# A change to a kernel

A Trainium2 kernel in raw Bass. Each change is traced through the code before it is run; then its result is given, and at the end why.

## The inputs

From the reference program:

~~~python
kernel_name = 'mk_seq_preln_d1_jaxref_r8_ea6a46'
_drawn_inputs = setup_inputs
def setup_inputs(seed: int=0):
    np.random.seed(seed)
    _w = jnp.asarray
    def _L0_attn_setup():
        import jax, jax.numpy as jnp
        import numpy as np
        NQ, NKV, HD, SW = (32, 8, 64, 64)
        QM = NQ // NKV
        def _rope_tables(L):
            inv_freq = (1.0 / 1024.0) ** jnp.linspace(0.0, 1.0, HD // 4)
            inv_freq = jnp.concatenate([inv_freq, jnp.zeros(HD // 4)])
            theta = jnp.arange(L, dtype=jnp.float32)[:, None] * inv_freq[None, :]
            return (jnp.cos(theta), jnp.sin(theta))
        def _apply_rope(x, cos, sin):
            x1, x2 = jnp.split(x, 2, axis=-1)
            return jnp.concatenate([x1 * cos + x2 * sin, -x1 * sin + x2 * cos], axis=-1)
        key = jax.random.key(seed)
        k1, k2, k3 = jax.random.split(key, 3)
        B, L, D = (1, 256, 256)
        x = jax.random.normal(k1, (B, L, D), jnp.float32)
        W_qkv = jax.random.normal(k2, (D, (NQ + 2 * NKV) * HD), jnp.float32) * 0.02
        W_out = jax.random.normal(k3, (NQ * HD, D), jnp.float32) * 0.02
        s = jnp.zeros((1, NKV, QM), jnp.float32)
        return {'x': x, 'W_qkv': W_qkv, 'W_out': W_out, 's': s}
    _L0_attn_in = _L0_attn_setup()
    def _L0_ffn_setup():
        import math
        import jax, jax.numpy as jnp
        import numpy as np
        NUM_EXPERTS = 8
        TOP_K = 2
        CAP_FACTOR = 1.25
        D_MODEL = 256
        D_HIDDEN = 1024
        B, S = (4, 256)
        key = jax.random.key(seed)
        ks = jax.random.split(key, 6)
        x = jax.random.normal(ks[0], (B, S, D_MODEL), dtype=jnp.float32)
        gating_w = jax.random.normal(ks[1], (D_MODEL, NUM_EXPERTS), dtype=jnp.float32) * (1.0 / math.sqrt(D_MODEL))
        w1 = jax.random.normal(ks[2], (NUM_EXPERTS, D_MODEL, D_HIDDEN), dtype=jnp.float32) * (1.0 / math.sqrt(D_MODEL))
        b1 = jnp.zeros((NUM_EXPERTS, D_HIDDEN), dtype=jnp.float32)
        w2 = jax.random.normal(ks[3], (NUM_EXPERTS, D_HIDDEN, D_MODEL), dtype=jnp.float32) * (1.0 / math.sqrt(D_HIDDEN))
        b2 = jnp.zeros((NUM_EXPERTS, D_MODEL), dtype=jnp.float32)
        return {'x': x, 'gating_w': gating_w, 'w1': w1, 'b1': b1, 'w2': w2, 'b2': b2}
    _L0_ffn_in = _L0_ffn_setup()
    _d = {'L0_attn_x': _L0_attn_in['x'], 'L0_attn_W_qkv': _L0_attn_in['W_qkv'], 'L0_attn_W_out': _L0_attn_in['W_out'], 'L0_attn_s': _L0_attn_in['s'], 'L0_ffn_gating_w': _L0_ffn_in['gating_w'], 'L0_ffn_w1': _L0_ffn_in['w1'], 'L0_ffn_b1': _L0_ffn_in['b1'], 'L0_ffn_w2': _L0_ffn_in['w2'], 'L0_ffn_b2': _L0_ffn_in['b2']}
    _x0 = _d['L0_attn_x']
    _d['L0_attn_x'] = jax.random.normal(jax.random.fold_in(jax.random.key(seed), 1), (4, 512, 256), dtype=_x0.dtype)
    del _x0
    return _d
def setup_inputs(seed=0):
    import zlib
    import numpy as np
    out = dict(_drawn_inputs(seed))
    spreads = {'L0_attn_s': (0.0, 0.1), 'L0_ffn_b1': (0.0, 0.1), 'L0_ffn_b2': (0.0, 0.1)}
    factors = {}
    for name, (base, spread) in spreads.items():
        noise = np.random.default_rng([zlib.crc32(name.encode()), seed]).standard_normal(out[name].shape)
        drawn = base * np.exp(spread * noise) if base else spread * noise
        out[name] = jnp.asarray(drawn.astype(out[name].dtype))
    for name, factor in factors.items():
        out[name] = (out[name] * factor).astype(out[name].dtype)
    return out
~~~

## The kernel

This version passes the check below. Parts that the changes do not touch are left out, as marked.

~~~python
from contextlib import ExitStack
import concourse.bass as bass
from concourse import mybir
from concourse.alu_op_type import AluOpType as ALU
F32 = mybir.dt.float32
F32R = mybir.dt.float32r
U32 = mybir.dt.uint32
ACT = mybir.ActivationFunctionType
AX = mybir.AxisListType.X
P = 128
B, L, D = 4, 512, 256
T = B * L
TILES = T // P
TPB = L // P
KC = D // P
NKV, QM, HD = 8, 4, 64
NQ = NKV * QM
GROUPS = B * NKV
BAND = 64
GW = QM * HD + 2 * HD
RH = HD // 4
PAIRS = QM // 2
UNITS = QM * TPB
E, HID, CAP, TOPK = 8, 1024, 640, 2
HC = HID // P
SLOTT = CAP // P
HALF = CAP // 2
EPS = 1e-5
SCALE = HD ** -0.5
MASKED = -3.0e38
NOWHERE = 1.0e6
ROW = D + 1 + E
RING = 6
BLK = 32
QUADS = P // BLK
BLOCKS = L // BLK
KV, Q01, Q23 = 0, 1, 2
CHUNKS = 3
def moe_layer(nc, x, w_qkv, w_out, sink, gate_w, w1, b1, w2, b2, rope, out):
    ctx = ExitStack()
    with ctx:
        slot_rows = nc.dram_tensor("slot_rows", (E * CAP, ROW), F32, kind="Internal").ap()
        v_rows = nc.dram_tensor("v_rows", (P, TPB * HD), F32, kind="Internal").ap()
        recip_rows = nc.dram_tensor("recip_rows", (P, BLK), F32, kind="Internal").ap()
        def sem(name):
            return ctx.enter_context(nc.semaphore(name))
        def sb(name, shape, dt=F32, c=ctx):
            return c.enter_context(nc.sbuf_tensor(name, shape, dt))
        banks = [ctx.enter_context(nc.psum_tensor(f"bank{i}", [P, 512], F32)) for i in range(8)]
        FFN2 = banks[3:8]
        PV, SCORE, PROJ = banks[0:4], banks[4:7], banks[7]
        SCORE_OF = [(1, 2), (0, 1), (2, 0), (1, 2), (0, 1), (2, 0), (1, 2), (1, 0)]
        LN_TILES = TILES - TPB
        x_sb = sb("x_sb", [P, TILES, D])
        identity = sb("identity", [P, P])
        stats = sb("stats", [P, LN_TILES, 6])
        mean_var = sb("mean_var", [P, LN_TILES, 2])
        var_eps = sb("var_eps", [P, LN_TILES])
        std = sb("std", [P, LN_TILES])
        rstd0 = sb("rstd0", [P, LN_TILES])
# ... lines 61 to 66 left out
        x2T = sb("x2T", [P, TPB * KC, P])
# ... lines 68 to 90 left out
        s_const = sem("s_const")
        s_x_in = [None] + [sem(f"s_x_in{b}") for b in range(1, B)]
        s_w_in = [sem(f"s_w_in{i}") for i in range(2)]
        s_w_hi = sem("s_w_hi")
        s_w_lo = sem("s_w_lo")
        s_v_out = sem("s_v_out")
        s_v_in = [sem(f"s_v_in{i}") for i in range(2)]
        s_recip_out = sem("s_recip_out")
        s_recip_in = sem("s_recip_in")
        s_wo_in = sem("s_wo_in")
        s_sink_in = sem("s_sink_in")
        s_small_in = sem("s_small_in")
        s_gate_in = sem("s_gate_in")
        s_bias_in = sem("s_bias_in")
        s_pool = sem("s_pool")
        s_pool2 = sem("s_pool2")
        s_ln = sem("s_ln")
        s_sink = sem("s_sink")
        s_denom = sem("s_denom")
        s_place = sem("s_place")
        s_route = sem("s_route")
        s_top = sem("s_top")
        s_var = sem("s_var")
        s_std = sem("s_std")
        s_log = sem("s_log")
        s_norm = sem("s_norm")
        s_norm_turned = sem("s_norm_turned")
        s_xT_hi = sem("s_xT_hi")
        s_xT_lo = sem("s_xT_lo")
        s_late = sem("s_late")
        s_turn = sem("s_turn")
# ... lines 122 to 147 left out
        s_zero_rows = sem("s_zero_rows")
# ... lines 149 to 198 left out
        wo_sb = sb("wo_sb", [P, NKV * 2, D], c=actx)
        xcur = [sb(f"xcur{i}", [P, 2, KC, L], F32R, c=actx) for i in range(2)]
        MASK_W = 2 * L - P
# ... lines 202 to 217 left out
        sink_exp = sb("sink_exp", [P, UNITS], c=actx)
# ... lines 219 to 223 left out
        ones, before = recip_wide[:, 0, 0:P], heads_sb[:, 0, 0:P]
# ... lines 225 to 245 left out
        AHEAD = {
# ... lines 247 to 249 left out
        def start_ahead(eng, name):
            for s in AHEAD[name]:
                eng.sem_inc(s, 1)
        def later(n):
            return not isinstance(n, int) or n > 0
        x_rows = x.rearrange("b (t p) d -> p (b t) d", p=P)
        out_rows = out.rearrange("b (t p) d -> p (b t) d", p=P)
        out_tokens = out.rearrange("b l d -> (b l) d")
        PROJ_PAIR_AT = {-16: 0, -14: 1}
        PROJ_AT = {-6: Q23}
        CHUNK_OUT_AT = {-14: (KV, Q01), -5: (Q23,)}
        TURN_V_AT, V_NEXT_AT = -8, -7
        ROT_AT = {1: Q23, -12: KV, -11: Q01}
        SPLIT_AT = -10
        PV_AT, at = {}, 0
        for n, blocks in [(20, 5), (22, 5), (24, 6)]:
            PV_AT[n] = range(at, at + blocks)
            at += blocks
        SINK_AT, DENOM_AT, RECIP_AT = 15, 16, 17
        HEADS_AT = 25
        Y_AT = {28: 0, 30: 1}
        Y_FIRST_OUT_AT, Y_OUT_AT, RESIDUAL_AT = 30, 31, 34
        ODD_ORDER = (1, 0)
        LAST_RESIDUAL_AT = {29: 0, 31: 1}
        def head_tile(n):
            return 2 * (n // 8) + n % 2, n // 2 % TPB
# ... lines 276 to 287 left out
                    if 0 <= done < B - 1:
                        route((g % NKV) * UNITS + n, done, False)
                    ahead(g * UNITS + n)
            for r in range(ROUTE_STEPS):
                route(r, B - 1, True)
        STATS_AT = {16 + 5: 1, 16 + 6: 3, 16 + 7: 0, 16 + 8: 2}
        VAR_AT, STD_AT, RSTD_AT = 16 + 10, 16 + 11, 16 + 12
        TURN_X_AT = 34
        X2T_AT = {35: (0, 1)}
        NORM2_AT = {37: 0, 38: 1, 40: 2, 42: 3}
        IDS_AT = 41
        LOGITS_AT, CENTRE_AT = 50, 51
        TOP_AT, SHIFT_AT, INDEX_AT, ONEHOT_AT, CHOSEN_AT = 52, 53, 53, 54, 55
        GATE_EXP_AT, GATE_SUM_AT, GATES_AT, TOP_SUM_AT, WEIGHTS_AT = 56, 57, 58, 59, 60
        COUNT_AT = 66
        PLACE_AT, PICK_AT, SLOT_AT, INDICES_AT = 67, 68, 69, 70
        SCATTER_AT = {75: 0, 76: 1, 78: 2, 91: 3, 92: 4, 94: 5, 107: 6, 108: 7}
        ROUTE_STEPS = 112
        def mean_part_of(eng):
            return eng.tensor_tensor(mean_part[:, :, :], mean_var[:, 0:TPB, 0].unsqueeze(2).broadcast_to([P, TPB, E]),
                                     gate_cols[:, :].unsqueeze(1).broadcast_to([P, TPB, E]), ALU.mult)
        def scale_logits(eng):
            return eng.tensor_tensor(logits[:, :, :], logits[:, :, :],
                                     rstd[:, 0:TPB].unsqueeze(2).broadcast_to([P, TPB, E]), ALU.mult)
        def shift_logits(eng):
            return eng.tensor_tensor(gates[:, :, :], logits[:, :, :],
                                     top_val[:, :, 0].unsqueeze(2).broadcast_to([P, TPB, E]), ALU.subtract)
        def mark_chosen(eng):
            return eng.tensor_tensor(chosen[:, :, :], onehot[:, :, 0, :],
                                     onehot[:, :, 1, :], ALU.add)
        def scale_gates(eng):
            return eng.tensor_tensor(gates[:, :, :], gates[:, :, :],
                                     gate_sum[:, :].unsqueeze(2).broadcast_to([P, TPB, E]), ALU.mult)
        def gates_of_chosen(eng):
            return eng.tensor_tensor(top_gates[:, :, :], gates[:, :, :], chosen[:, :, :].bitcast(F32), ALU.mult)
        def weights_of(eng):
            return eng.tensor_tensor(xn2[:, :, D + 1:ROW], gates[:, :, :],
                                     top_sum[:, :].unsqueeze(2).broadcast_to([P, TPB, E]), ALU.mult)
        def pick(eng):
            return eng.tensor_tensor(picked[:, :, :, :], onehot[:, :, :, :],
                                     prefix[:, :, :].unsqueeze(2).broadcast_to([P, TPB, TOPK, E]), ALU.mult)
        LATE_STATS_AT = {(b - 1) * UNITS + 3 + 2 * t: (b - 1) * TPB + t for b in range(1, B) for t in range(TPB)}
        LATE_VAR_AT, LATE_STD_AT, LATE_RSTD_AT = 2 * UNITS + 10, 2 * UNITS + 10, 2 * UNITS + 11
        LATE_PERIODS = [3, 4, 5, 6, 7, 8, 12, 13, 15, 16, 20, 21]
        LATE_NORM_AT = {p * UNITS + 2: i for i, p in enumerate(LATE_PERIODS)}
        LATE_TURN_AT = {p * UNITS + 4: i for i, p in enumerate(LATE_PERIODS)}
        LATE_HI_AT = {p * UNITS + 6: i for i, p in enumerate(LATE_PERIODS)}
        LATE_LO_AT = {p * UNITS + 7: i for i, p in enumerate(LATE_PERIODS)}
        def xT_part(n, part):
            b, t = divmod(n, TPB)
            return xcur[b % 2][:, part, :, t * P:(t + 1) * P]
        NORM_BANKS = banks[0:4]
        def norm_bank(n):
            return NORM_BANKS[n] if n < TPB else PROJ
        def chunk_bank(c):
            return PV[3] if c == KV else PROJ
        def turned_bank(half, last):
            return PV[2 + half] if last else PV[1 + half]
        def count_bank(last):
            return PV[3] if last else PV[1]
        def chunk_cols(c):
            return slice(QM * HD, GW) if c == KV else slice((c - Q01) * P, (c - Q01) * P + P)
        block = ctx.enter_context(nc.Block())
        @block.sync
        def _(sp):
            for t in range(TPB):
                sp.dma_start(x_sb[:, t, :], x_rows[:, t, :]).then_inc(s_tile_in[t], 16)
            QW, KW = NQ * HD, NKV * HD
            w_rows = w_qkv.rearrange("(c p) n -> p c n", p=P)
            def load_w(g, j):
                if later(g - 1):
                    sp.wait_ge(s_w_lo, g - 1)
                k = g % NKV
                sp.dma_start(w_raw[j][:, :, 0:QM * HD],
                             w_rows[:, :, bass.ds(k * (QM * HD), QM * HD)]).then_inc(s_w_in[j], 16)
                sp.dma_start(w_raw[j][:, :, QM * HD:QM * HD + HD],
                             w_rows[:, :, bass.ds(k * HD + QW, HD)]).then_inc(s_w_in[j], 16)
                sp.dma_start(w_raw[j][:, :, QM * HD + HD:GW],
                             w_rows[:, :, bass.ds(k * HD + (QW + KW), HD)]).then_inc(s_w_in[j], 16)
            def swap_halves(g, c):
                q = g * CHUNKS + c
                sp.wait_ge(s_chunk_out, q + 1)
                for base in (0,) if c == KV else (0, HD):
                    for to, of in ((0, HD // 2), (HD // 2, 0)):
                        sp.dma_start(swap_sb[c][base + to:base + to + RH, :],
                                     chunk_sb[c][base + of:base + of + RH, :]).then_inc(s_swapped[c], 16)
            def k_twice(g, j):
                sp.wait_ge(s_rot, g * CHUNKS + 1)
                sp.dma_start(qk_st[j][HD:P, PAIRS, :], qk_st[j][0:HD, PAIRS, :]).then_inc(s_k_twice, 16)
            def v_out(g):
                sp.wait_ge(s_v_next, g + 1)
                if g > 0:
                    sp.wait_ge(s_v_in[(g - 1) % 2], ((g - 1) // 2 + 1) * (16 * QUADS))
                sp.dma_start(v_rows, v_next[:, :, :].rearrange("p t d -> p (t d)")).then_inc(s_v_out, 16)
            def v_in(g, j):
                sp.wait_ge(s_v_out, g * 16 + 16)
                if later(g - 1):
                    sp.wait_ge(s_pv, g - 1 + 1)
                for a in range(QUADS):
                    sp.dma_start(v_quads[j][a * BLK:(a + 1) * BLK, :, :],
                                 v_rows.rearrange("(c j) n -> j c n", j=BLK)).then_inc(s_v_in[j], 16)
            def load_x(b):
                sp.dma_start(x_sb[:, b * TPB:(b + 1) * TPB, :],
                             x_rows[:, b * TPB:(b + 1) * TPB, :]).then_inc(s_x_in[b], 16)
            def load_wo(k):
                for p in range(PAIRS):
                    sp.dma_start(wo_sb[p * HD:(p + 1) * HD, 2 * k:2 * k + 2, :],
                                 w_out.rearrange("(k m d) n -> d k m n", m=QM, d=HD)[:, k, 2 * p:2 * p + 2, :]
                                 ).then_inc(s_wo_in, 16)
            def recip_out(g):
                sp.wait_ge(s_recip, g + 1)
                if g > 0:
                    sp.wait_ge(s_recip_in, g * 32)
                sp.dma_start(recip_rows, recip_t[:, :]).then_inc(s_recip_out, 16)
            def recip_spread(g):
                sp.wait_ge(s_recip_out, g * 16 + 16)
                if later(2 * g):
                    sp.wait_ge(s_heads, 2 * g + 1)
                for p in range(PAIRS):
                    sp.dma_start(recip_wide[p * HD:(p + 1) * HD, :, :].rearrange("p a (c i) -> p a c i", i=BLK),
                                 recip_rows.rearrange("(x a c) i -> x a c i", x=1, a=QUADS)[:, :, p * 8:p * 8 + 8, :]
                                 .broadcast_to([HD, QUADS, 8, BLK])).then_inc(s_recip_in, 16)
            load_w(0, 0)
            sp.dma_start(rope_sb[:, :, :], rope).then_inc(s_small_in, 16)
            sp.dma_start(sink_all[:, :], sink.rearrange("a k m -> a (k m)").partition_broadcast(P)
                         .rearrange("p a n -> p (a n)")).then_inc(s_sink_in, 16)
            sp.dma_start(gate_sb[:, :, :], gate_w.rearrange("(c p) e -> p c e", p=P)).then_inc(s_gate_in, 16)
            load_w(1, 1)
            v_out(0)
            v_in(0, 0)
            swap_halves(0, Q23)
            load_x(1)
            load_w(2, 0)
            def zero_rows(e):
                sp.dma_start(slot_rows[e * CAP:(e + 1) * CAP, :].rearrange("(p j) d -> p j d", p=P),
                             x2T[:, 0:KC + 1, :].rearrange("p c d -> p (c d)")[:, 0:ROW].unsqueeze(1)
                             .broadcast_to([P, CAP // P, ROW])).then_inc(s_zero_rows, 16)
            def out_init(b):
                sp.wait_ge(s_residual, (b + 1) * 2 * NKV)
                sp.dma_start(out_rows[:, b * TPB:(b + 1) * TPB, :],
                             x_sb[:, b * TPB:(b + 1) * TPB, :]).then_inc(s_out_init, 16)
            for g in range(GROUPS - 1):
                if g > 0:
# ... lines 431 to 434 left out
                k_twice(g + 1, (g + 1) % 2)
                if g + 3 < GROUPS:
                    load_w(g + 3, (g + 3) % 2)
                v_out(g + 1)
                v_in(g + 1, (g + 1) % 2)
                swap_halves(g + 1, Q23)
                if g < NKV:
                    load_wo(g)
                if g + 2 < B:
                    load_x(g + 2)
                if g < E:
                    zero_rows(g)
                if g % NKV == 1 and g > NKV:
                    out_init(g // NKV - 1)
            sp.wait_ge(s_proj, GROUPS * CHUNKS)
            sp.dma_start(w1_raw[:, :, :], w1[0].rearrange("(c p) n -> p c n", p=P)).then_inc(s_w1_in, 16)
            sp.dma_start(w2_raw[:, :, :], w2[0].rearrange("(c p) n -> p c n", p=P)).then_inc(s_w2_in, 16)
            recip_out(GROUPS - 2)
# ... lines 453 to 461 left out
            def slots_in(e):
                if e > 1:
                    sp.wait_ge(s_added, (e - 1) * SLOTT * 16)
                sp.dma_start(slots[e % 2][:, :, :], slot_rows[e * CAP:(e + 1) * CAP, :]
                             .rearrange("(p j) d -> p j d", j=SLOTT)).then_inc(s_slots_in[e % 2], 16)
# ... lines 467 to 477 left out
        def _(pool):
            steps = [0]
            def own(ins):
                steps[0] += 1
                ins.then_inc(s_pool, 1)
                pool.wait_ge(s_pool, steps[0])
            own(nc.gpsimd.memset(identity[:, :], 0.0))
            nc.gpsimd.affine_select(out=identity[:, :], in_=identity[:, :], compare_op=ALU.not_equal, fill=1.0,
                                    base=0, pattern=[[-1, P]], channel_multiplier=1).then_inc(s_const, 1)
            for buf in swap_sb:
                nc.gpsimd.memset(buf[:, :], 0.0)
            own(nc.gpsimd.memset(x2T[:, 0:KC + 1, :], 0.0))
            nc.gpsimd.memset(x2T[:, KC, 0:1].bitcast(U32), int(NOWHERE)).then_inc(s_const, 1)
            def split(g, j, half):
                pool.wait_ge(s_w_in[j], half * 48 + 48)
                if later(g - 1):
                    pool.wait_ge(s_proj, (g - 1) * CHUNKS)
                nc.gpsimd.tensor_copy(w_hi[j][:, :, :], w_raw[j][:, :, :]).then_inc(s_w_hi, 1)
                pool.wait_ge(s_w_hi, g + 1)
                if g == 0:
                    pool.wait_ge(s_norm, TPB)
                nc.gpsimd.tensor_tensor(w_lo[j][:, :, :], w_raw[j][:, :, :], w_hi[j][:, :, :].bitcast(F32),
                                        ALU.subtract).then_inc(s_w_lo, 1)
            pool.wait_ge(s_const, 2)
            for a in range(QUADS):
                own(nc.gpsimd.iota(mask[a * BLK:(a + 1) * BLK, :].rearrange("p (t c j) -> p t c j", c=QUADS, j=BLK),
# ... lines 504 to 515 left out
            pool.wait_ge(s_pool2, 3)
            nc.gpsimd.tensor_copy(before_r[:, :], before[:, :]).then_inc(s_const, 1)
            split(0, 0, 0)
            before_group = steps[0]
            ROT_STEPS = 2
            def rotate(g, j, c):
                q = g * CHUNKS + c
                rows = slice(0, HD) if c == KV else slice(0, P)
                pool.wait_ge(s_chunk_out, q + 1)
                pool.wait_ge(s_swapped[c], g * 32 if c == KV else g * 64 if c == Q01 else (g + 1) * 64)
                if c == KV and g > 1:
                    pool.wait_ge(s_scores, (g - 1) * UNITS)
# ... lines 528 to 532 left out
                if q == Q23:
                    pool.wait_ge(s_rot, Q23)
                nc.gpsimd.tensor_tensor(qk_st[j][rows, PAIRS if c == KV else c - Q01, :], straight, swapped,
                                        ALU.add).then_inc(s_rot, 1)
            pool.wait_ge(s_small_in, 16)
            def pool_step(n, g, j):
# ... lines 539 to 543 left out
                if n == SINK_AT:
                    pool.wait_ge(s_neg_max, g * UNITS + UNITS)
                    nc.gpsimd.tensor_tensor(
                        sink_arg[:, :].rearrange("p (c t h) -> p c t h", c=PAIRS, h=2),
                        neg_max[j][:, :].rearrange("p (c t h) -> p c t h", c=PAIRS, h=2),
                        sink_all[:, (g % NKV) * QM:(g % NKV + 1) * QM].rearrange("p (c h) -> p c h", h=2).unsqueeze(2)
                        .broadcast_to([P, PAIRS, TPB, 2]), ALU.add).then_inc(s_sink_arg, 1)
                if n == DENOM_AT:
                    pool.wait_ge(s_probs, g * UNITS + UNITS)
                    pool.wait_ge(s_sink_exp, g + 1)
                    if later(g):
                        pool.wait_ge(s_recip, g)
                    nc.gpsimd.tensor_tensor(denom[:, :], sums[j][:, :], sink_exp[:, :], ALU.add).then_inc(s_denom, 1)
                if n == RESIDUAL_AT and g < GROUPS - 1:
                    for i, odd in enumerate(ODD_ORDER):
# ... lines 559 to 564 left out
            def pool_route(r, b, last):
# ... lines 566 to 570 left out
                if r in SCATTER_AT:
                    c = SCATTER_AT[r]
                    if c == 0:
                        pool.wait_ge(s_routed, b + 1)
                        pool.wait_ge(s_zero_rows, 16 * E)
                        pool.wait_ge(s_ids, b + 1)
                        pool.wait_ge(s_weights, b + 1)
                    if c % TOPK == 0:
                        pool.wait_ge(s_norm2, b * TPB + c // TOPK + 1)
                    nc.gpsimd.indirect_dma_start(
                        slot_rows, bass.IndirectOffsetOnAxis(ap=scatter_idx[:, c:c + 1], axis=0),
                        xn2[:, c // TOPK, :], None, bounds_check=E * CAP - 1, oob_is_err=False).then_inc(s_scattered, 16)
            split(1, 1, 0)
            all_periods(pool, pool_step, pool_route, lambda m: None)
            def add_rows(e):
                pool.wait_ge(s_out_init, 16 * B)
                if e > 0:
                    pool.wait_ge(s_added, e * SLOTT * 16)
                for s in range(SLOTT):
                    pool.wait_ge(s_weighted, e * SLOTT + s + 1)
                    nc.gpsimd.indirect_dma_start(
                        out_tokens, bass.IndirectOffsetOnAxis(ap=slots[e % 2][:, s, D:D + 1].bitcast(U32), axis=0),
                        expert_sb[:, s, :], None, bounds_check=T - 1, oob_is_err=False,
                        compute_op=ALU.add).then_inc(s_added, 16)
# ... lines 595 to 603 left out
                if e > 0:
                    add_rows(e - 1)
            add_rows(E - 1)
            pool.wait_ge(s_added, E * SLOTT * 16)
        @block.scalar
        def _(act):
            def inverse_root(n, tiles):
                nc.scalar.activation(std[:, 0:tiles], var_eps[:, 0:tiles], ACT.Ln).then_inc(s_log, 1)
                act.wait_ge(s_log, n + 1)
                nc.scalar.activation(rstd0[:, 0:tiles], std[:, 0:tiles], ACT.Exp, scale=-0.5).then_inc(s_std, 1)
            def root(n):
                act.wait_ge(s_var, n + 1)
                inverse_root(n, (TPB, LN_TILES)[n])
            def norm_hi(n):
                act.wait_ge(s_norm_turned, n + 1)
                if n // TPB > 1:
                    act.wait_ge(s_proj, (n // TPB - 1) * NKV * CHUNKS)
                nc.scalar.activation(xT_part(n, 0), norm_bank(n)[:, 0:D].rearrange("p (c q) -> p c q", c=KC),
                                     ACT.Copy).then_inc(s_xT_hi, 1)
            def chunk_out(g, c):
                q = g * CHUNKS + c
                act.wait_ge(s_proj, q + 1 if g == 0 or c == Q23 else g * CHUNKS + 2)
                if g > 0:
                    act.wait_ge(s_rot, q - CHUNKS + 1)
                if c == Q23:
                    act.wait_ge(s_v_turned, g + 1)
                nc.scalar.activation(chunk_sb[c][:, :].rearrange("p (c a i) -> p a c i", a=QUADS, i=BLK),
                                     chunk_bank(c)[:, :].rearrange("p (a c i) -> p a c i", a=QUADS, i=BLK),
                                     ACT.Copy).then_inc(s_chunk_out, 1)
            def v_copy(g):
                act.wait_ge(s_v_turned, g + 1)
                if g > 0:
                    act.wait_ge(s_v_out, g * 16)
                nc.scalar.activation(v_next[:, :, :], PROJ[:, 0:TPB * HD].rearrange("p (c d) -> p c d", d=HD),
                                     ACT.Copy).then_inc(s_v_next, 1)
            def act_step(n, g, j):
                if n in CHUNK_OUT_AT:
                    for c in CHUNK_OUT_AT[n]:
                        chunk_out(g, c)
                if n == V_NEXT_AT:
                    v_copy(g)
                if 0 <= n < UNITS:
                    act.wait_ge(s_neg_max, g * UNITS + n + 1)
                    nc.scalar.activation(probs[(g * UNITS + n) % RING][:, :], probs[(g * UNITS + n) % RING][:, :], ACT.Exp,
                                         bias=neg_max[j][:, n:n + 1], scale=-1.0,
                                         accum_out=sums[j][:, n:n + 1]).then_inc(s_probs, 1)
                if n == Y_FIRST_OUT_AT and g < GROUPS - 1:
                    act.wait_ge(s_y_high, 2 * g + 2)
                    if later(g):
                        act.wait_ge(s_residual, 2 * g - 1)
                    nc.scalar.activation(y_sb[1][:, 1, :], PV[3][:, 0:D], ACT.Copy).then_inc(s_y_first_out, 1)
                if n == Y_OUT_AT and g < GROUPS - 1:
                    act.wait_ge(s_y, 2 * g + 2 + 1)
                    nc.scalar.activation(y_sb[1][:, 0, :], PV[1][:, 0:D], ACT.Copy).then_inc(s_y_out, 1)
                    if later(g):
                        act.wait_ge(s_residual, 2 * g)
                    for second in range(2):
                        ins = nc.scalar.activation(y_sb[0][:, second, :], PV[2 * second][:, 0:D], ACT.Copy)
                    ins.then_inc(s_y_out, 1)
                if n == SINK_AT:
                    act.wait_ge(s_sink_arg, g + 1)
                    if later(g):
                        act.wait_ge(s_denom, g)
                    nc.scalar.activation(sink_exp[:, :], sink_arg[:, :], ACT.Exp).then_inc(s_sink_exp, 1)
            root(0)
            for n in range(TPB):
                norm_hi(n)
            chunk_out(0, KV)
            chunk_out(0, Q01)
            v_copy(0)
            chunk_out(0, Q23)
            def act_ahead(m):
                if m == LATE_STD_AT:
                    root(1)
                if m in LATE_NORM_AT:
                    i = LATE_NORM_AT[m]
                    act.wait_ge(s_late, 1)
                    act.wait_ge(s_v_out, (LATE_PERIODS[i] + 1) * 16)
                    nc.scalar.activation(xn1, x_sb[:, TPB + i, :], ACT.Identity,
                                         bias=bias_late[:, i:i + 1], scale=rstd_late[:, i:i + 1]).then_inc(s_norm, 1)
                if m in LATE_HI_AT:
                    norm_hi(TPB + LATE_HI_AT[m])
            X2T_LAST = max(X2T_AT)
            def norm2(b, t):
                if t == 0:
                    act.wait_ge(s_rstd, b + 1)
                    if later(b):
                        act.wait_ge(s_scattered, b * (16 * TPB * TOPK))
                nc.scalar.activation(xn2[:, t, 0:D], x_sb[:, b * TPB + t, :], ACT.Identity,
                                     bias=norm_bias[:, t:t + 1], scale=rstd[:, t:t + 1]).then_inc(s_norm2, 1)
            def act_route(r, b, last):
                if r == (X2T_LAST + 1 if last else STD_AT):
                    act.wait_ge(s_var, b + 3)
                    inverse_root(b + 2, TPB)
                if r in X2T_AT:
                    act.wait_ge(s_zero_rows, 16 * E)
                    for half in X2T_AT[r]:
                        act.wait_ge(s_x_turned, b * 2 + half + 1)
                        nc.scalar.activation(x2T[:, half * 4:half * 4 + 4, :],
                                             turned_bank(half, last)[:, :].rearrange("p (c q) -> p c q", c=4),
                                             ACT.Copy).then_inc(s_x2T, 1)
                if r in NORM2_AT and not last:
                    norm2(b, NORM2_AT[r])
                if r == GATE_EXP_AT:
                    act.wait_ge(s_shifted, b + 1)
                    nc.scalar.activation(gates[:, :, :], gates[:, :, :], ACT.Exp).then_inc(s_gate_exp, 1)
                    if last:
                        for t in range(TPB):
                            norm2(b, t)
# ... lines 713 to 718 left out
            def w1_split(e):
                act.wait_ge(s_w1_in, e * 16 + 16)
                if later(e):
                    act.wait_ge(s_hidden, e * HC)
                nc.scalar.activation(w1_hi[:, :, :], w1_raw[:, :, :], ACT.Copy).then_inc(s_w1_hi, 1)
            def w2_split(e):
                act.wait_ge(s_w2_in, e * 16 + 16)
                if e > 1:
                    act.wait_ge(s_expert, (e - 1) * SLOTT)
                nc.scalar.activation(w2_hi[e % 2][:, :, :], w2_raw[:, :, :], ACT.Copy).then_inc(s_w2_hi, 1)
            def slots_split(e):
                for c in range(3):
                    act.wait_ge(s_slots_turned, e * 3 + (c + 1))
                    n0, n1 = c * 512, min(KC * CAP, c * 512 + 512)
                    nc.scalar.activation(slots_hi[:, n0:n1], banks[c][:, 0:n1 - n0],
                                         ACT.Copy).then_inc(s_slots_hi, 1)
            def relus(e):
                for c in range(HC):
                    n = e * HC + c
                    act.wait_ge(s_hidden, n + 1)
                    if later(n - 1):
                        act.wait_ge(s_hidden_lo, n - 1)
                    for half in range(2):
                        ins = nc.scalar.activation(hidden[c % 2][:, half * HALF:(half + 1) * HALF],
                                                   banks[4 + 2 * (c % 2) + half][:, 0:HALF], ACT.Relu,
                                                   bias=b1_sb[:, e, c:c + 1])
                    ins.then_inc(s_relu, 1)
            def weigh(e):
                for s in range(SLOTT):
                    act.wait_ge(s_expert_sb, e * SLOTT + s + 1)
                    nc.scalar.activation(expert_sb[:, s, :], expert_sb[:, s, :], ACT.Copy,
                                         scale=slots[e % 2][:, s, D + 1 + e:D + 2 + e]).then_inc(s_weighted, 1)
            w1_split(0)
            w2_split(0)
# ... lines 753 to 761 left out
        def _(dve):
            start_ahead(dve, "dve")
            ln_steps, route_steps = [0], [0]
            def ln(ins):
                ln_steps[0] += 1
                ins.then_inc(s_ln, 1)
                dve.wait_ge(s_ln, ln_steps[0])
            def var_of(tiles):
                nc.vector.tensor_scalar(var_eps[:, 0:tiles], mean_var[:, 0:tiles, 1], EPS, None, ALU.add).then_inc(s_var, 1)
            def rstd_of(n, tiles):
                dve.wait_ge(s_std, n + 1)
                ln(nc.vector.tensor_tensor(newton[:, 0:tiles], rstd0[:, 0:tiles], rstd0[:, 0:tiles], ALU.mult))
                ln(nc.vector.tensor_tensor(newton[:, 0:tiles], newton[:, 0:tiles], var_eps[:, 0:tiles], ALU.mult))
                ln(nc.vector.tensor_scalar(newton[:, 0:tiles], newton[:, 0:tiles], -0.5, 1.5, ALU.mult, ALU.add))
                ln(nc.vector.tensor_tensor(rstd[:, 0:tiles], rstd0[:, 0:tiles], newton[:, 0:tiles], ALU.mult))
            def layernorm(n, first, tiles):
                for t in range(tiles):
                    dve.wait_ge(s_tile_in[t], 16)
                    ln(nc.vector.bn_stats(stats[:, t, :], x_sb[:, first + t, :]))
                    ln(nc.vector.bn_aggr(mean_var[:, t, :], stats[:, t, :]))
                var_of(tiles)
                rstd_of(n, tiles)
            def normalise(n, t):
                nc.vector.tensor_scalar(xn2[:, n % TPB, 0:D], x_sb[:, n, :], mean_var[:, t, 0:1],
                                        rstd[:, t:t + 1], ALU.subtract, ALU.mult).then_inc(s_norm, 1)
            def norm_lo(n):
                dve.wait_ge(s_xT_hi, n + 1)
                nc.vector.tensor_tensor(xT_part(n, 1), norm_bank(n)[:, 0:D].rearrange("p (c q) -> p c q", c=KC),
                                        xT_part(n, 0).bitcast(F32), ALU.subtract).then_inc(s_xT_lo, 1)
            def dve_step(n, g, j):
                if 0 <= n < UNITS:
                    U = g * UNITS + n
                    h, t = head_tile(n)
                    dve.wait_ge(s_scores, U + 1)
                    nc.vector.tensor_tensor_reduce(
                        probs[(g * UNITS + n) % RING][:, :], SCORE[SCORE_OF[n // 2][n % 2]][:, :], mask[:, L - P - t * P:2 * L - P - t * P], -SCALE,
                        sink_neg[:, (g % NKV) * QM + h:(g % NKV) * QM + h + 1], ALU.add, ALU.min, neg_max[j][:, n:n + 1]).then_inc(s_neg_max, 1)
                u = n - 3
                if 0 <= u < UNITS and u % 2 == 0:
# ... lines 801 to 871 left out
                def step(ins):
                    route_steps[0] += 1
                    ins.then_inc(s_route, 1)
                    dve.wait_ge(s_route, route_steps[0])
# ... lines 876 to 977 left out
            def dve_ahead(m):
                if m in LATE_STATS_AT:
                    i = LATE_STATS_AT[m]
                    dve.wait_ge(s_x_in[1 + i // TPB], 16)
                    ln(nc.vector.bn_stats(stats[:, i, :], x_sb[:, TPB + i, :]))
                    ln(nc.vector.bn_aggr(mean_var[:, i, :], stats[:, i, :]))
# ... lines 984 to 993 left out
            def slots_split(e):
                for c in range(3):
                    n0, n1 = c * 512, min(KC * CAP, c * 512 + 512)
                    dve.wait_ge(s_slots_hi, e * 3 + (c + 1))
                    nc.vector.tensor_tensor(slots_lo[:, n0:n1], banks[c][:, 0:n1 - n0],
                                            slots_hi[:, n0:n1].bitcast(F32), ALU.subtract).then_inc(s_slots_lo, 1)
            def hidden_split(e):
                if later(e):
                    dve.wait_ge(s_expert, e * SLOTT)
                for c in range(HC):
                    n = e * HC + c
                    dve.wait_ge(s_relu, n + 1)
                    nc.vector.tensor_copy(hidden_hi[:, c, :], hidden[c % 2][:, :]).then_inc(s_hidden_hi, 1)
                    dve.wait_ge(s_hidden_hi, n + 1)
                    nc.vector.tensor_tensor(hidden_lo[:, c, :], hidden[c % 2][:, :],
                                            hidden_hi[:, c, :].bitcast(F32), ALU.subtract).then_inc(s_hidden_lo, 1)
            def rows_out(e):
                if later(e):
                    dve.wait_ge(s_added, e * SLOTT * 16)
                for s in range(SLOTT):
                    dve.wait_ge(s_expert, e * SLOTT + (s + 1))
                    nc.vector.tensor_tensor(expert_sb[:, s, :], FFN2[s][:, 0:D],
                                            b2_sb[:, e, :], ALU.add).then_inc(s_expert_sb, 1)
# ... lines 1017 to 1024 left out
        def _(pe):
            start_ahead(pe, "pe")
            pe.wait_ge(s_const, 2)
            def turn_norm(n):
                pe.wait_ge(s_norm, n + 1)
                for kc in range(KC):
                    ins = nc.tensor.transpose(norm_bank(n)[:, kc * P:(kc + 1) * P],
                                              xn2[:, n, kc * P:(kc + 1) * P] if n < TPB else xn1[:, kc * P:(kc + 1) * P],
                                              identity[:, :])
                ins.then_inc(s_norm_turned, 1)
            def pe_ahead(m):
                if m in LATE_TURN_AT:
                    pe.wait_ge(s_chunk_out, (m // UNITS + 1) * CHUNKS + Q01 + 1)
                    turn_norm(TPB + LATE_TURN_AT[m])
            def project(g, j, c):
                q = g * CHUNKS + c
                if c == KV:
                    pe.wait_ge(s_w_lo, g + 1)
                    pe.wait_ge(s_xT_lo, (g // NKV + 1) * TPB)
                if c == Q23:
                    pe.wait_ge(s_v_next, g + 1)
                for kc in range(KC):
                    for m, (part, w) in enumerate([(0, w_hi[j]), (1, w_hi[j]), (0, w_lo[j])]):
                        ins = nc.tensor.matmul(chunk_bank(c)[:, :], w[:, kc, chunk_cols(c)], xcur[g // NKV % 2][:, part, kc, :],
                                               start=(kc == 0 and m == 0), stop=(kc == KC - 1 and m == 2))
                ins.then_inc(s_proj, 1)
# ... lines 1051 to 1069 left out
            def turn_v(g):
                pe.wait_ge(s_chunk_out, g * CHUNKS + Q01 + 1)
                if g - 1 in LATE_PERIODS:
                    pe.wait_ge(s_xT_lo, TPB + LATE_PERIODS.index(g - 1) + 1)
                for c in range(TPB):
                    ins = nc.tensor.transpose(PROJ[:, c * HD:(c + 1) * HD],
                                              chunk_sb[KV][HD:P, c * P:(c + 1) * P],
                                              identity[HD:P, HD:P])
                ins.then_inc(s_v_turned, 1)
            def pe_step(n, g, j):
                if 0 <= n < UNITS and n % 2 == 0:
                    h, t = head_tile(n)
                    U = g * UNITS + n
                    if n == 0:
                        pe.wait_ge(s_rot, g * CHUNKS + Q01 + 1)
                        pe.wait_ge(s_k_twice, g * 16 + 16)
                    if n == UNITS // 2:
                        pe.wait_ge(s_rot, g * CHUNKS + Q23 + 1)
                    if later(U - 1):
                        pe.wait_ge(s_neg_max, U - 1)
                    for hh in range(2):
                        half = slice(hh * HD, (hh + 1) * HD)
                        nc.tensor.matmul(SCORE[SCORE_OF[n // 2][hh]][:, :], qk_st[j][half, h // 2, t * P:(t + 1) * P],
                                         qk_st[j][half, PAIRS, :], start=True, stop=True).then_inc(s_scores, 1)
                if n in PV_AT:
                    if PV_AT[n][0] == 0:
# ... lines 1096 to 1099 left out
                        if g + 2 < GROUPS:
                            pe.wait_ge(s_chunk_out, (g + 2) * CHUNKS + KV + 1)
                        if g % NKV == 1 and g > NKV:
                            pe.wait_ge(s_x2T, 2 * (g // NKV))
# ... lines 1104 to 1120 left out
                if n in PROJ_AT:
                    project(g, j, PROJ_AT[n])
                if n in Y_AT:
                    half = Y_AT[n]
                    pe.wait_ge(s_heads, 2 * g + (half if g == GROUPS - 1 else 1) + 1 + 1)
                    if g < NKV and half == 0:
                        pe.wait_ge(s_wo_in, (g + 1) * (16 * PAIRS))
                    if g == GROUPS - 1:
                        for a in (2 * half, 2 * half + 1):
                            for h in range(2):
                                ins = nc.tensor.matmul(
                                    PV[half][:, (a % 2) * D:(a % 2 + 1) * D], heads_sb[:, a, h * P:(h + 1) * P],
                                    wo_sb[:, (g % NKV) * 2 + h, :], start=(h == 0), stop=(h == 1))
# ... lines 1134 to 1157 left out
            pe.wait_ge(s_gate_in, 16)
            pe.wait_ge(s_const, 3)
            pe.wait_ge(s_xT_lo, TPB)
            for kc in range(KC):
# ... lines 1162 to 1208 left out
            pe.wait_ge(s_place, B)
            nc.tensor.transpose(PV[3][:, 0:E * HC], b1_rows[:, :], identity[0:E * HC, 0:E * HC]).then_inc(s_b1_turned, 1)
            def turn_slots(e):
                pe.wait_ge(s_slots_in[e % 2], (e // 2) * 16 + 16)
                if later(e):
                    pe.wait_ge(s_slots_lo, e * 3)
                    pe.wait_ge(s_hidden, e * HC)
                for m in range(KC * SLOTT):
                    kc, s = divmod(m, SLOTT)
                    ins = nc.tensor.transpose(banks[m // 4][:, (m % 4) * P:(m % 4 + 1) * P],
                                              slots[e % 2][:, s, kc * P:(kc + 1) * P], identity[:, :])
                    if m % 4 == 3 or m == KC * SLOTT - 1:
                        ins.then_inc(s_slots_turned, 1)
# ... lines 1222 to 1239 left out
            def to_rows(e):
                pe.wait_ge(s_w2_lo, e + 1)
                W2X = [(hidden_hi, w2_hi[e % 2]), (hidden_hi, w2_lo[e % 2]), (hidden_lo, w2_hi[e % 2])]
                for s in range(SLOTT):
                    for c in range(HC):
                        if s == 0:
                            pe.wait_ge(s_hidden_lo, e * HC + (c + 1))
                        for m, (a, w) in enumerate(W2X):
                            ins = nc.tensor.matmul(FFN2[s][:, 0:D], a[:, c, s * P:(s + 1) * P], w[:, c, :],
                                                   start=(c == 0 and m == 0), stop=(c == HC - 1 and m == 2))
                    ins.then_inc(s_expert, 1)
# ... lines 1251 to 1270 left out
_INS = ["L0_attn_x", "L0_attn_W_qkv", "L0_attn_W_out", "L0_attn_s", "L0_ffn_gating_w",
        "L0_ffn_w1", "L0_ffn_b1", "L0_ffn_w2", "L0_ffn_b2"]
def kernel(**inputs):
# ... lines 1274 to 1278 left out
    for name in _INS:
        a = np.ascontiguousarray(inputs[name])
        arrays[f"in_{name}"] = a
        args.append(nc.dram_tensor(f"in_{name}", a.shape, F32, kind="ExternalInput").ap())
    arrays["rope"] = rope_tables()
    args.append(nc.dram_tensor("rope", arrays["rope"].shape, F32, kind="ExternalInput").ap())
    args.append(nc.dram_tensor("out", (B, L, D), F32, kind="ExternalOutput").ap())
# ... lines 1286 to 1289 left out
~~~

## The check

Each version is built for the chip and then run in the instruction-level simulator with its race detector on. The run must end, and the outputs must be finite and agree with the reference within bounds. A version can fail by a data race, a semaphore race, a deadlock, NaN or inf, wrong values, a read of memory that it has not written, or a refusal by the build. The simulator fills memory that was never written with NaN and refuses most reads of bytes that still belong to an earlier tile.

## Change 1, to the kernel above

~~~diff
--- before.py
+++ after.py
@@ -97,7 +97,7 @@
         s_v_in = [sem(f"s_v_in{i}") for i in range(2)]
         s_recip_out = sem("s_recip_out")
         s_recip_in = sem("s_recip_in")
-        s_wo_in = sem("s_wo_in")
+        s_wo_in = [sem(f"s_wo_in{i}") for i in range(2)]
         s_sink_in = sem("s_sink_in")
         s_small_in = sem("s_small_in")
         s_gate_in = sem("s_gate_in")
@@ -112,7 +112,6 @@
         s_top = sem("s_top")
         s_var = sem("s_var")
         s_std = sem("s_std")
-        s_log = sem("s_log")
         s_norm = sem("s_norm")
         s_norm_turned = sem("s_norm_turned")
         s_xT_hi = sem("s_xT_hi")
@@ -257,7 +256,7 @@
         out_tokens = out.rearrange("b l d -> (b l) d")
         PROJ_PAIR_AT = {-16: 0, -14: 1}
         PROJ_AT = {-6: Q23}
-        CHUNK_OUT_AT = {-14: (KV, Q01), -5: (Q23,)}
+        CHUNK_OUT_AT = {-15: KV, -14: Q01, -5: Q23}
         TURN_V_AT, V_NEXT_AT = -8, -7
         ROT_AT = {1: Q23, -12: KV, -11: Q01}
         SPLIT_AT = -10
@@ -291,10 +290,10 @@
             for r in range(ROUTE_STEPS):
                 route(r, B - 1, True)
         STATS_AT = {16 + 5: 1, 16 + 6: 3, 16 + 7: 0, 16 + 8: 2}
-        VAR_AT, STD_AT, RSTD_AT = 16 + 10, 16 + 11, 16 + 12
+        VAR_AT, STD_AT, RSTD_AT = 16 + 10, 32 + 7, 32 + 11
         TURN_X_AT = 34
         X2T_AT = {35: (0, 1)}
-        NORM2_AT = {37: 0, 38: 1, 40: 2, 42: 3}
+        NORM2_AT = {44: 0, 45: 1, 46: 2, 47: 3}
         IDS_AT = 41
         LOGITS_AT, CENTRE_AT = 50, 51
         TOP_AT, SHIFT_AT, INDEX_AT, ONEHOT_AT, CHOSEN_AT = 52, 53, 53, 54, 55
@@ -327,7 +326,7 @@
             return eng.tensor_tensor(picked[:, :, :, :], onehot[:, :, :, :],
                                      prefix[:, :, :].unsqueeze(2).broadcast_to([P, TPB, TOPK, E]), ALU.mult)
         LATE_STATS_AT = {(b - 1) * UNITS + 3 + 2 * t: (b - 1) * TPB + t for b in range(1, B) for t in range(TPB)}
-        LATE_VAR_AT, LATE_STD_AT, LATE_RSTD_AT = 2 * UNITS + 10, 2 * UNITS + 10, 2 * UNITS + 11
+        LATE_VAR_AT, LATE_STD_AT, LATE_RSTD_AT = 2 * UNITS + 10, 2 * UNITS + 12, 2 * UNITS + 15
         LATE_PERIODS = [3, 4, 5, 6, 7, 8, 12, 13, 15, 16, 20, 21]
         LATE_NORM_AT = {p * UNITS + 2: i for i, p in enumerate(LATE_PERIODS)}
         LATE_TURN_AT = {p * UNITS + 4: i for i, p in enumerate(LATE_PERIODS)}
@@ -386,14 +385,6 @@
                 for a in range(QUADS):
                     sp.dma_start(v_quads[j][a * BLK:(a + 1) * BLK, :, :],
                                  v_rows.rearrange("(c j) n -> j c n", j=BLK)).then_inc(s_v_in[j], 16)
-            def load_x(b):
-                sp.dma_start(x_sb[:, b * TPB:(b + 1) * TPB, :],
-                             x_rows[:, b * TPB:(b + 1) * TPB, :]).then_inc(s_x_in[b], 16)
-            def load_wo(k):
-                for p in range(PAIRS):
-                    sp.dma_start(wo_sb[p * HD:(p + 1) * HD, 2 * k:2 * k + 2, :],
-                                 w_out.rearrange("(k m d) n -> d k m n", m=QM, d=HD)[:, k, 2 * p:2 * p + 2, :]
-                                 ).then_inc(s_wo_in, 16)
             def recip_out(g):
                 sp.wait_ge(s_recip, g + 1)
                 if g > 0:
@@ -416,12 +407,7 @@
             v_out(0)
             v_in(0, 0)
             swap_halves(0, Q23)
-            load_x(1)
             load_w(2, 0)
-            def zero_rows(e):
-                sp.dma_start(slot_rows[e * CAP:(e + 1) * CAP, :].rearrange("(p j) d -> p j d", p=P),
-                             x2T[:, 0:KC + 1, :].rearrange("p c d -> p (c d)")[:, 0:ROW].unsqueeze(1)
-                             .broadcast_to([P, CAP // P, ROW])).then_inc(s_zero_rows, 16)
             def out_init(b):
                 sp.wait_ge(s_residual, (b + 1) * 2 * NKV)
                 sp.dma_start(out_rows[:, b * TPB:(b + 1) * TPB, :],
@@ -438,12 +424,6 @@
                 v_out(g + 1)
                 v_in(g + 1, (g + 1) % 2)
                 swap_halves(g + 1, Q23)
-                if g < NKV:
-                    load_wo(g)
-                if g + 2 < B:
-                    load_x(g + 2)
-                if g < E:
-                    zero_rows(g)
                 if g % NKV == 1 and g > NKV:
                     out_init(g // NKV - 1)
             sp.wait_ge(s_proj, GROUPS * CHUNKS)
@@ -607,13 +587,11 @@
             pool.wait_ge(s_added, E * SLOTT * 16)
         @block.scalar
         def _(act):
-            def inverse_root(n, tiles):
-                nc.scalar.activation(std[:, 0:tiles], var_eps[:, 0:tiles], ACT.Ln).then_inc(s_log, 1)
-                act.wait_ge(s_log, n + 1)
-                nc.scalar.activation(rstd0[:, 0:tiles], std[:, 0:tiles], ACT.Exp, scale=-0.5).then_inc(s_std, 1)
+            def square_root(tiles):
+                nc.scalar.activation(std[:, 0:tiles], var_eps[:, 0:tiles], ACT.Sqrt).then_inc(s_std, 1)
             def root(n):
                 act.wait_ge(s_var, n + 1)
-                inverse_root(n, (TPB, LN_TILES)[n])
+                square_root((TPB, LN_TILES)[n])
             def norm_hi(n):
                 act.wait_ge(s_norm_turned, n + 1)
                 if n // TPB > 1:
@@ -638,8 +616,7 @@
                                      ACT.Copy).then_inc(s_v_next, 1)
             def act_step(n, g, j):
                 if n in CHUNK_OUT_AT:
-                    for c in CHUNK_OUT_AT[n]:
-                        chunk_out(g, c)
+                    chunk_out(g, CHUNK_OUT_AT[n])
                 if n == V_NEXT_AT:
                     v_copy(g)
                 if 0 <= n < UNITS:
@@ -668,11 +645,33 @@
             root(0)
             for n in range(TPB):
                 norm_hi(n)
+            act.wait_ge(s_const, 1)
+            nc.scalar.activation(sink_exp[:, 0:1], identity[:, 0:1], ACT.Exp)
             chunk_out(0, KV)
             chunk_out(0, Q01)
             v_copy(0)
             chunk_out(0, Q23)
+            def load_x(b):
+                act.dma_start(x_sb[:, b * TPB:(b + 1) * TPB, :],
+                             x_rows[:, b * TPB:(b + 1) * TPB, :]).then_inc(s_x_in[b], 16)
+            def load_wo(k):
+                for p in range(PAIRS):
+                    act.dma_start(wo_sb[p * HD:(p + 1) * HD, 2 * k:2 * k + 2, :],
+                                 w_out.rearrange("(k m d) n -> d k m n", m=QM, d=HD)[:, k, 2 * p:2 * p + 2, :]
+                                 ).then_inc(s_wo_in[k % 2], 16)
+            def zero_rows(e):
+                act.dma_start(slot_rows[e * CAP:(e + 1) * CAP, :].rearrange("(p j) d -> p j d", p=P),
+                             x2T[:, 0:KC + 1, :].rearrange("p c d -> p (c d)")[:, 0:ROW].unsqueeze(1)
+                             .broadcast_to([P, CAP // P, ROW])).then_inc(s_zero_rows, 16)
+            X_LOAD_AT = {1: 1, UNITS + 3: 2, 2 * UNITS + 3: 3}
             def act_ahead(m):
+                if m in X_LOAD_AT:
+                    load_x(X_LOAD_AT[m])
+                if m < NKV * UNITS and m % UNITS == 8:
+                    load_wo(m // UNITS)
+                if m < E * UNITS and m % UNITS == 13:
+                    act.wait_ge(s_const, 2)
+                    zero_rows(m // UNITS)
                 if m == LATE_STD_AT:
                     root(1)
                 if m in LATE_NORM_AT:
@@ -694,7 +693,7 @@
             def act_route(r, b, last):
                 if r == (X2T_LAST + 1 if last else STD_AT):
                     act.wait_ge(s_var, b + 3)
-                    inverse_root(b + 2, TPB)
+                    square_root(TPB)
                 if r in X2T_AT:
                     act.wait_ge(s_zero_rows, 16 * E)
                     for half in X2T_AT[r]:
@@ -770,6 +769,7 @@
                 nc.vector.tensor_scalar(var_eps[:, 0:tiles], mean_var[:, 0:tiles, 1], EPS, None, ALU.add).then_inc(s_var, 1)
             def rstd_of(n, tiles):
                 dve.wait_ge(s_std, n + 1)
+                ln(nc.vector.reciprocal(rstd0[:, 0:tiles], std[:, 0:tiles]))
                 ln(nc.vector.tensor_tensor(newton[:, 0:tiles], rstd0[:, 0:tiles], rstd0[:, 0:tiles], ALU.mult))
                 ln(nc.vector.tensor_tensor(newton[:, 0:tiles], newton[:, 0:tiles], var_eps[:, 0:tiles], ALU.mult))
                 ln(nc.vector.tensor_scalar(newton[:, 0:tiles], newton[:, 0:tiles], -0.5, 1.5, ALU.mult, ALU.add))
@@ -1124,7 +1124,7 @@
                     half = Y_AT[n]
                     pe.wait_ge(s_heads, 2 * g + (half if g == GROUPS - 1 else 1) + 1 + 1)
                     if g < NKV and half == 0:
-                        pe.wait_ge(s_wo_in, (g + 1) * (16 * PAIRS))
+                        pe.wait_ge(s_wo_in[g % 2], (g // 2 + 1) * (16 * PAIRS))
                     if g == GROUPS - 1:
                         for a in (2 * half, 2 * half + 1):
                             for h in range(2):
~~~

### Trace

1. The diff, hunk by hunk.
 - `s_wo_in` becomes two semaphores; `s_log` is removed.
 - `CHUNK_OUT_AT` becomes `{-15: KV, -14: Q01, -5: Q23}`.
 - `STD_AT` moves 27 to 39, `RSTD_AT` 28 to 43, `NORM2_AT` to 44..47; `LATE_STD_AT` and `LATE_RSTD_AT` become 44 and 47.
 - `load_x`, `load_wo` and `zero_rows` move from the SP queue to the ACT queue, at steps of `act_ahead`.
 - `inverse_root` (Ln, Exp) becomes `square_root` (Sqrt), and `rstd_of` gains a `reciprocal`.
 - A warm-up Exp writes `sink_exp[:, 0:1]`.
 - The projection wait uses `s_wo_in[g % 2]`.

2. `s_wo_in`. `load_wo(k)` adds 32 to `s_wo_in[k % 2]`. PE at g waits `(g // 2 + 1) * 32`: g=0 needs 32 on [0], g=1 32 on [1], g=2 64 on [0], g=7 128 on [1]. Four loads per parity give 128. Can load k+2 fill the count for k? ACT issues load k+2 at m=(k+2)*16+8, and the wait for k is at n=28 of group k, about m=16k+28, so load k+2 (m=16k+40) is issued later in the plan. Is this ordered? ACT between them passes `Y_OUT_AT` = 31 for group k, m=16k+31, which waits `s_y >= 2k+3`. That is raised after PE's projection at n=28 or 30, hence after PE's wait. So load k+2 is issued after the wait. Load k+1, on the other semaphore, cannot disturb it. For k=7 nothing follows. Closed.

3. `s_x_in[b]` has one load each: 16. DVE reads block b at m=(b-1)*16+3 and on. `X_LOAD_AT` places b=1 at m=1, b=2 at 19, b=3 at 35. DVE's first read of b=2 is at LATE_STATS m=19, of b=3 at m=35. Does DVE's wait hold up something ACT needs before its load? ACT at m=19 must first finish its steps through m=18 and part of m=19, whose `s_neg_max` waits need DVE step 19 at most if `act_step` runs before `act_ahead`. The printed tail of `all_periods` calls `ahead(g * UNITS + n)` last, so `act_step` for n=3 waits `neg_max` of unit 19, which DVE emits in `dve_step` before its own ahead call. DVE then blocks in `dve_ahead(19)` until the load lands, and ACT reaches the load after the waits of step 19. ACT's waits at step 19 are `s_neg_max` for U=19, and group 0's n=19, which is not in the ACT lists. `act_route` runs only for b finished. No cycle. For m=35: ACT step n=3 of g=2, and n=19 of g=1: same. For m=1: stats at m=3. Closed.

4. Does the x_sb load have prior readers or writers? The slots 4..15 of `x_sb` are first written by these loads. ACT's late norm of block b reads `x_sb` after `s_late`, which follows the statistics. Closed.

5. `zero_rows(e)` at m=16e+13, e=0..7, sources `x2T[:, 0:3, :]`, set by Pool (zeros, then the NOWHERE store) with `s_const`. The semaphore `s_const` gets +1 after identity, +1 after the NOWHERE store, +1 at `before_r`. ACT waits `s_const >= 2`; the first memset is waited by `own` before the second. Who overwrites `x2T`? `act_route` at `X2T_AT` waits `s_zero_rows >= 128`. Block 0's route starts after group 7, m at least 128; `zero_rows(7)` is at m=125. All eight are issued on the same queue before, so no deadlock. Pool's `SCATTER_AT` c=0 also waits 128. Closed.

6. Is `s_const >= 1` for the warm-up exact? Identity's `affine_select` is the first increment and the NOWHERE memset the second. If the third or second arrives earlier, it would still be after the first, except that Pool instructions are not ordered across cores: increment 1 comes from `affine_select`, and `own(memset x2T)` only waits `s_pool`, not `s_const`. Could NOWHERE's increment come before `affine_select`'s? The Trainium skill's GPSIMD page says each core takes instruction N+1 once its share of N is done, and completion needs all eight cores; each core finishes N before N+1, so N completes first. PE already waits 2. The warm-up's value is unused anyway. Is the semaphore wait a race to the detector? Both increments come from one engine in order. Closed.

7. The warm-up writes `sink_exp[:, 0:1]` with no increment. The next writer of `sink_exp` is ACT itself at n=15, g=0, and the reader is Pool's `denom`, which waits `s_sink_exp >= 1`. A same-engine write after write has many ACT instructions between, and ACT is strict FIFO. But does the detector see an order? ACT waits `s_neg_max` between, and that chain starts at DVE, from PE, from Pool rotations that wait `s_chunk_out` from ACT instructions issued after the warm-up; in-order completion covers it. `sink_exp` lies in `actx`, which opens later than some buffers; does something alias it? It is allocated under `actx` along with `wo_sb`; other buffers on `actx` bytes come in the FFN phase. The input is finite (0 or 1). Closed.

8. Reciprocal chain. `rstd_of` waits `s_std`, then `rstd0 = 1/std` by DVE, `ln` waits on it, then the Newton step y*(1.5-0.5*v*y²). Sqrt is positive since var+EPS > 0; Sqrt error gets squared away. Who writes `rstd0` else? Only ACT before; now only DVE. `std` is overwritten by ACT at the next root: is it ordered after DVE's reciprocal? root(1) waits `s_var >= 2`, issued by DVE after the first `layernorm` with its `ln` waits. Route b's root waits `s_var >= b+3`, and DVE reaches that var after finishing earlier `rstd_of`, provided its var for the route comes after the late rstd. Route 0's var is at m≥128+26, late rstd at m=47. For consecutive routes var (r=26) of b+1 comes after rstd (r=43) of b, as a route lasts 112. Closed.

9. Window of `var_eps`: written at r=26, read at r=43; nothing else writes between, since late var was at 42. For the last route, ACT runs the root at r=36 (`X2T_LAST + 1`), while DVE's RSTD_AT is 43 if used; `dve_route` is left out. The old RSTD_AT 28 with ACT at 36 passed, as DVE merely waits; but if `x_turned` or another depended on it, ACT waited only `s_var`. Now later, milder.

10. `mean_part`, `scale_logits` and `norm_bias` need rstd: NORM2 at 44 waits `s_rstd >= b+1`, raised at r=43. Logits are scaled from r=51 on. The scatter at 75 waits `s_norm2`. IDS_AT=41 writes the id column of `xn2`, apart from columns 0:D. If `rstd` has a reader before 43 in a hidden line, that is not visible; the named uses are at 51 on. In route b, the earlier readers of `rstd` end at r=51 of the previous one. `norm2(t=0)` waits scattered counts. Closed on what is printed.

11. `CHUNK_OUT_AT` with KV at -15. `chunk_out(g, KV)` waits `s_proj >= g*3+2`. PE issues `PROJ_PAIR_AT` halves at -16 and -14; `project_pair` is left out, but the wait for `g * CHUNKS + 2` means both projections have finished. At n=-15 for group g+1, the current group's step is 1; PE reaches -14 at current step 2. ACT therefore blocks at step 1 until PE passes its step 2. Does PE's step 2 need ACT's step-1 or later work? PE at current n=2 issues scores U=2,3 with `later(U-1)` wait `s_neg_max >= U-1`, i.e. units 0..U-2 of DVE. DVE, with `neg_max` of unit U-2, writes the scores into `probs[... % 6]`, an earlier probs slot needing transposes of units six back. Those need ACT's Exp of the previous group's units, done. DVE's step for u=n-3 turns probabilities of units at or before the previous group's 15. PE has no work at the earlier group's n=18, and Y at 28/30 belongs to current step 12/14. So PE's step 2 needs at most unit 0 or 1 neg_max, with no ACT exponent from step 1. If ACT handles group g+1's -15 before or after its own Exp of n=1, DVE at n=1,2 needs scores only. PROJECT's bank PV[3] for KV: its former reader at Y_FIRST_OUT is current step 14, done earlier.

12. Is there a hidden PE wait between at current step 17..18 of the previous group? PV starts at n=20 (current 4), waiting `s_chunk_out >= (g+2)*3+1`, which KV's copy at step 1 supplies sooner. Late norm turning at m%16=4 waits `s_chunk_out` Q01, also after step 2. Late norm on ACT at m%16=2 waits `s_v_out`, unaffected. Closed.

13. The late root at m=44 (ACT), DVE rstd at 47. LATE_NORM first at m=50 waits `s_late`. DVE waiting at 47 on ACT's 44: ACT's step 12 of g=2 needs `neg_max` 44. Closed.

14. Removal from SP: `load_x`, `load_wo` and `zero_rows` carried no waits, so no ordering went. `w_out` and `wo_sb` have no prior user. Plain same-dtype DMAs from ACT are allowed by the Trainium skill's DMA page. Eight `zero_rows` share one semaphore, waited only at the full 128. The SP loop's `out_init` writes come from `x_sb` after `s_residual`.

15. Weighing. The riskiest new access is the `std`/`rstd0` rewrite moved to r=39 and 43, closed by `s_std`, `s_var` and the `ln` waits, and the KV wait at -15, closed because PE's step 2 needs only DVE's first maxima. No printed line leads to a failure; the forecast is a pass.

Verdict before the run: it passes the check (chance of passing: 77 in 100).

### Result

The version passed the check. It also gave the right result on a Trainium2 chip.

## Why change 1 passed

A near version failed with a semaphore race:

~~~text
SemaphoreRace: PE (I-8762) waits for semaphore $113 s_wo_in >= 96, which can be met by Activation (I-2904) (incremented it to 80), Activation (I-2905) (incremented it to 96) and also by Activation (I-2971) (incremented it to 112), Activation (I-2972) (incremented it to 128): on hardware the wait may pass after either.
~~~

From that version to this one:

~~~diff
--- before.py
+++ after.py
@@ -98,5 +98,5 @@
         s_recip_out = sem("s_recip_out")
         s_recip_in = sem("s_recip_in")
-        s_wo_in = sem("s_wo_in")
+        s_wo_in = [sem(f"s_wo_in{i}") for i in range(2)]
         s_sink_in = sem("s_sink_in")
         s_small_in = sem("s_small_in")
@@ -659,5 +659,5 @@
                     act.dma_start(wo_sb[p * HD:(p + 1) * HD, 2 * k:2 * k + 2, :],
                                  w_out.rearrange("(k m d) n -> d k m n", m=QM, d=HD)[:, k, 2 * p:2 * p + 2, :]
-                                 ).then_inc(s_wo_in, 16)
+                                 ).then_inc(s_wo_in[k % 2], 16)
             def zero_rows(e):
                 act.dma_start(slot_rows[e * CAP:(e + 1) * CAP, :].rearrange("(p j) d -> p j d", p=P),
@@ -1125,5 +1125,5 @@
                     pe.wait_ge(s_heads, 2 * g + (half if g == GROUPS - 1 else 1) + 1 + 1)
                     if g < NKV and half == 0:
-                        pe.wait_ge(s_wo_in, (g + 1) * (16 * PAIRS))
+                        pe.wait_ge(s_wo_in[g % 2], (g // 2 + 1) * (16 * PAIRS))
                     if g == GROUPS - 1:
                         for a in (2 * half, 2 * half + 1):
~~~

The easiest break was `load_wo` on the ACT queue. Load k is issued at m = 16k+8 and load k+1 at 16k+24, while PE waits for load k in `Y_AT` at n = 28, or 16k+28. Two loads can be in flight.

The near version counted both on one `s_wo_in`. PE's wait for 96 is the g = 2 wait. The message says load 2's increments (to 80 and 96) or load 3's (to 112 and 128) can meet it; matching the instruction ids to loads 2 and 3 follows from the values. The Trainium skill's DMA page gives the rule: DMAs in flight that share a semaphore can fill each other's count, so an in-flight slot whose count is waited for alone, while another is in flight, needs its own.

Here `then_inc(s_wo_in[k % 2], 16)` separates loads k and k+1, and PE waits for `(g // 2 + 1) * (16 * PAIRS)`. Load k+2 reuses the semaphore at 16k+40, after ACT's `act.wait_ge(s_y, 2 * g + 2 + 1)` at 16k+31. That count likely follows PE's wait; the `s_y` increments are left out. The simulator and chip runs both passed. In the original kernel `load_wo` ran on SP behind other waits; lines there are left out, so its full protection is not visible.

The trace in hindsight. The forecast was right. Step 2 decided it: it separated adjacent loads by parity and ordered load k+2 behind `Y_OUT_AT`, the cause that the near message confirms. Steps 14 and 10 hold false statements, which did not change the forecast. Step 14 says that no ordering went because the moved helpers carried no waits, but on the SP queue they stood behind the waits of `v_out`, `v_in` and `swap_halves`, and that order was lost; the split `s_wo_in` keeps load k+1's increments out of the count that PE waits for with load k, and the new `act.wait_ge(s_const, 2)` supplies order on the ACT queue. Step 10 says that `mean_part` needs `rstd`, but `mean_part_of` reads `mean_var` and `gate_cols` only; it also puts the named uses of `rstd` at 51 on, while `norm2` reads it from r = 44, behind `s_rstd`. The last step called the `std`/`rstd0` rewrite and the KV wait the riskiest places, though the near version shows `s_wo_in` was one that really broke.

Step 2 rests on unprinted `s_y` increments, steps 3 and 11 partly on the unprinted body of `all_periods` and `project_pair`, and steps 9 and 10 on the unprinted `dve_route`. The simulator pass settles these doubts for the checker: no deadlock from the KV copy at -15, and no early reader of `rstd` that went wrong. The chip run gave the right result as well.

To carry over. When DMA loads move to another queue and keep a counted semaphore, compare each load's issue point with the wait for the previous one; if two can be in flight at a wait that counts only the first, check that they use separate semaphores and that each semaphore's reuse is ordered after the wait or after the increments that the wait counted.
